# A change to a kernel

A Trainium2 kernel in raw Bass. Each change is traced through the code before it is run; then its result is given, and at the end why.

## The inputs

From the reference program:

~~~python
kernel_name = 'mk_flamingo_gated_d4_seqx_r8_42c45b'
~~~

The reference program's inputs, by name, type and shape:

~~~text
x: float32 [32, 128, 128]
ctx_1024: float32 [32, 128, 128]
mask_Bx1x1xS2_ik0: int32 [32, 1, 1, 128]
mask_1x1xSxS2_ff0: float32 [1, 1, 128, 128]
g_xattn: float32 [4]
g_ffn: float32 [4]
L0_xattn_Wq: float32 [128, 128]
L0_xattn_bq: float32 [128]
L0_xattn_Wk: float32 [128, 128]
L0_xattn_bk: float32 [128]
L0_xattn_Wv: float32 [128, 128]
L0_xattn_bv: float32 [128]
L0_xattn_Wo: float32 [128, 128]
L0_xattn_bo: float32 [128]
L0_ffn_router_w: float32 [8, 128]
L0_ffn_router_b: float32 [8]
L0_ffn_expert_weights: float32 [8, 128, 128]
L1_xattn_w_q: float32 [1024, 128]
L1_xattn_w_k: float32 [1024, 128]
L1_xattn_w_v: float32 [1024, 128]
L1_xattn_w_o: float32 [128, 1024]
L1_ffn_Wr: float32 [128, 8]
L1_ffn_W1: float32 [8, 128, 512]
L1_ffn_b1: float32 [8, 512]
L1_ffn_W2: float32 [8, 512, 128]
L1_ffn_b2: float32 [8, 128]
L2_xattn_Wq: float32 [128, 128]
L2_xattn_bq: float32 [128]
L2_xattn_Wk: float32 [128, 128]
L2_xattn_bk: float32 [128]
L2_xattn_Wv: float32 [128, 128]
L2_xattn_bv: float32 [128]
L2_xattn_Wo: float32 [128, 128]
L2_xattn_bo: float32 [128]
L2_ffn_rW1: float32 [128, 256]
L2_ffn_rb1: float32 [256]
L2_ffn_rW2: float32 [256, 4]
L2_ffn_rb2: float32 [4]
L2_ffn_We1: float32 [4, 128, 512]
L2_ffn_be1: float32 [4, 512]
L2_ffn_We2: float32 [4, 512, 128]
L2_ffn_be2: float32 [4, 128]
L3_xattn_Wq: float32 [128, 128]
L3_xattn_bq: float32 [128]
L3_xattn_Wk: float32 [128, 128]
L3_xattn_bk: float32 [128]
L3_xattn_Wv: float32 [8, 8]
L3_xattn_bv: float32 [8]
L3_xattn_Wo: float32 [128, 8]
L3_xattn_bo: float32 [128]
L3_ffn_w1: float32 [512, 128]
L3_ffn_conv_w: float32 [512, 1, 3]
L3_ffn_conv_b: float32 [512]
L3_ffn_w2: float32 [128, 512]
~~~

## The kernel

This version passes the check below. Parts that the changes do not touch are left out, as marked.

~~~python
import numpy as np
import concourse.bass as bass
from concourse import mybir
from contextlib import ExitStack
F32 = mybir.dt.float32
BF16 = mybir.dt.bfloat16
I32 = mybir.dt.int32
ALU = mybir.AluOpType
ACT = mybir.ActivationFunctionType
X_AXIS = mybir.AxisListType.X
NB, S, D = 32, 128, 128
NP = NB // 2
P = 128
H = 16
DK = D // H
DKW = 64
QUADS = H // 4
LN_EPS = 1e-5
NEG = -1.0e9
NEVER = -1.0e30
def wait(eng, sem, value):
    if isinstance(value, int) and value <= 0:
        return
    eng.wait_ge(sem, value)
# ... lines 25 to 54 left out
class Chain:
    def __init__(self, eng, sem):
        self.eng, self.sem, self.count = eng, sem, 0
    def __call__(self, ins):
        self.count += 1
        ins.then_inc(self.sem, 1)
        self.eng.wait_ge(self.sem, self.count)
def cols(t, b, n):
    return t[:, bass.ds(b * n, n)]
def keep_clock(nc, st, bank, n):
    for _ in range(n):
        nc.tensor.matmul(bank, st.identb[:, :], st.own_rows[:, 0:4, :].rearrange("p b k -> p (b k)"), start=True, stop=True)
class Loads:
    def __init__(self, nc, name):
        self.sem, self.total = nc.alloc_semaphore(f"loaded_{name}"), 0
    def __call__(self, eng, to, source):
        eng.dma_start(to, source).then_inc(self.sem, 16)
        self.total += 16
def weight_tiles(nc, st, sb):
    st.small = {}
# ... lines 75 to 77 left out
        st.small[layer] = dict(w_q=tile("w_q", [P, D]), w_k=tile("w_k", [P, D]), w_v=tile("w_v", [P, D]),
                               w_o=tile("w_o", [P, D]),
                               b_q=tile("b_q", [P, 1]), b_k=tile("b_k", [P, 1]), b_v=tile("b_v", [P, D]),
                               b_o=tile("b_o", [P, D]))
    shared = sb("early_weights_or_value_parts", [P, 3 * GB * QUADS * (4 * 32 + DK)])
    st.v_parts = shared[:, :].bitcast(BF16).rearrange("p (s u k) -> p s u k", s=3, k=4 * 32 + DK)
    st.wide = {n: shared[:, i * H * DKW:(i + 1) * H * DKW] for i, n in enumerate(("w_q", "w_k", "w_v", "w_o"))}
    st.linear = dict(w_e=shared[:, 4 * H * DKW:4 * H * DKW + 8 * D].rearrange("p (e d) -> p e d", d=D), w_r=sb("w_r_f0", [P, 8]),
                     b_r=sb("b_r_f0", [P, 8]))
    st.wide["w_o"] = st.wide["w_o"].rearrange("p (c n) -> p c n", n=D)
    st.capacity = dict(w_r=sb("w_r_f1", [P, 8]), b1=sb("b1_f1", [P, 8, 4]), b2=sb("b2_f1", [P, 8]))
    st.gelu = dict(r_w1=sb("r_w1_f2", [P, 2 * D]), r_w2=sb("r_w2_f2", [P, 2, 4]), r_b1=sb("r_b1_f2", [P, 2]),
                   r_b2=sb("r_b2_f2", [P, 4]), w1=sb("w1_f2", [P, 4, 512]), w2=sb("w2_f2", [P, 4, 4, D]),
                   b1=sb("b1_f2", [P, 16]), b2=sb("b2_f2", [P, 4 * D]))
    spare = sb("conv_weights_or_copies", [P, 8 * 512])
    st.early_spare = shared[:, 0:8 * 512].bitcast(BF16).rearrange("p (n k c) -> p n k c", n=2, k=8)
    st.conv_spare = spare[:, :].bitcast(BF16).rearrange("p (n k c) -> p n k c", n=2, k=8)
    st.conv = dict(w1=spare[:, 0:512], w2=spare[:, 512:1024], taps=spare[:, 1024:2560].rearrange("p (k h) -> p k h", k=3),
                   conv_b=sb("conv_b_f3", [P, 512]), w_tap=spare[:, 2560:4096].rearrange("p (k h) -> p k h", k=3),
                   w2_int=sb("w2_int_f3", [P, 4, D], BF16),
                   bias3=sb("bias3_f3", [P, 512], BF16), out_scale=sb("out_scale_f3", [P, 1]))
    st.loads = {n: Loads(nc, n) for n in ("attn0", "linear", "wide", "capacity", "attn2", "gelu", "attn3", "conv")}
def load_small(st, arg, eng, layer):
# ... lines 101 to 106 left out
    if layer == 3:
        for h in range(H):
            own = slice(h * DK, (h + 1) * DK)
            load(eng, t["w_v"][own, own], arg[pre + "Wv"])
            load(eng, t["b_v"][:, own], arg[pre + "bv"].partition_broadcast(P))
            load(eng, t["w_o"][own, :], arg[pre + "Wo"])
# ... lines 113 to 150 left out
    load(eng, t["taps"][:, :, :].rearrange("p k h -> p (k h)"),
         arg["L3_ffn_conv_w"].rearrange("k h -> (k h)").partition_broadcast(P))
    load(eng, t["conv_b"][:, :], arg["L3_ffn_conv_b"].partition_broadcast(P))
def setup(nc, st, arg):
    with ExitStack() as ctx:
# ... lines 156 to 162 stand in the diff
        def _(sp):
            for c in range(4):
                sp.dma_start(st.x[:, c * chunk * D:(c + 1) * chunk * D].rearrange("p (b d) -> p b d", d=D),
                             arg["x"][c * chunk:(c + 1) * chunk].rearrange("b p d -> p b d")).then_inc(x_in[c], 16)
            sp.wait_ge(w_zero, 1)
            load_small(st, arg, sp, 0)
            load_linear(st, arg, sp)
        @block.gpsimd
        def _(pool):
            nc.gpsimd.memset(st.small[3]["w_v"][:, :], 0.0).then_inc(w_zero, 1)
            nc.gpsimd.memset(st.ident[:, :], 0.0)
# ... lines 174 to 181 stand in the diff
            nc.gpsimd.memset(st.ones_pad[:, 3 * DK:4 * DK], 1.0)
            nc.gpsimd.affine_select(out=st.ident[:, :], in_=st.ident[:, :], compare_op=ALU.not_equal, fill=1.0,
                                    base=0, pattern=[[-1, P]], channel_multiplier=1)
            nc.gpsimd.affine_select(out=st.tri[:, :], in_=st.tri[:, :], compare_op=ALU.is_gt, fill=0.0,
# ... lines 186 to 207 stand in the diff
            act.dma_start(st.gates[:, 4:8], arg["g_ffn"].partition_broadcast(P)).then_inc(g_in, 16)
            act.wait_ge(g_in, 32)
            nc.scalar.activation(st.tanh_g[:, :], st.gates[:, :], ACT.Tanh)
        @block.vector
        def _(dve):
            dve.wait_ge(consts, 1)
            nc.vector.tensor_copy(st.identb[:, :], st.ident[:, :])
# ... lines 215 to 218 left out
            nc.vector.tensor_reduce(st.ident32[:, :], st.ident[:, :].rearrange("p (g t) -> p t g", t=32), axis=X_AXIS, op=ALU.add)
def norm_scalars(nc, st, ctx, tag):
    chain, var_ready, std_ready, rstd_ready = (nc.alloc_semaphore(f"{n}_{tag}")
                                               for n in ("ln_chain", "ln_var", "ln_std", "ln_rstd"))
    s6 = st.stats[:, :].rearrange("p (b s) -> p b s", s=6)
    def on_vector(dve):
        link = Chain(dve, chain)
        t, var = st.ln_tmp, st.ln_var
        link(nc.vector.tensor_tensor(t[:, :], s6[:, :, 1], s6[:, :, 4], ALU.add))
# ... lines 228 to 230 left out
        link(nc.vector.tensor_tensor(var[:, :], s6[:, :, 2], s6[:, :, 5], ALU.add))
        link(nc.vector.tensor_scalar(var[:, :], var[:, :], 1.0 / D, LN_EPS, ALU.mult, ALU.add))
        nc.vector.scalar_tensor_tensor(out=var[:, :], in0=t[:, :], scalar=0.25, in1=var[:, :],
                                       op0=ALU.mult, op1=ALU.add).then_inc(var_ready, 1)
# ... lines 235 to 255 left out
def heads_apart(v_pad, r, odd):
    return v_pad[:, r, :].rearrange("p (u k) -> p u k", u=QUADS)[:, :, 0:128] \
        .rearrange("p u (j c) -> p u j c", c=32)[:, :, :, odd:2 * DK:2]
def attention_small(nc, st, arg, layer, mask=None, select=False):
    GW = GB * S
    KV0, TQ0 = (3, NG) if select else (EARLY, 2)
    with ExitStack() as ctx:
        def sb(n, shape, dt=F32):
            return ctx.enter_context(nc.sbuf_tensor(f"{n}_{layer}", shape, dt))
        def ps(n, width, dt=F32):
            return ctx.enter_context(nc.psum_tensor(f"{n}_{layer}", [P, width], dt))
        def sem(n):
            return nc.alloc_semaphore(f"{n}_{layer}")
        w_q, w_k, w_v, w_o, b_q, b_k, b_v, b_o = (st.small[layer][n] for n in "w_q w_k w_v w_o b_q b_k b_v b_o".split())
        loaded, n_loaded = st.loads[f"attn{layer}"].sem, st.loads[f"attn{layer}"].total
# ... lines 271 to 276 left out
        q_rep, k_rep = ([sb(f"{n}{i}", [P, 8, GW], BF16) for i in range(RING - 1)] + [spare[:, i, :, :]]
                        for i, n in enumerate(("q_rep", "k_rep")))
        v_pad, spread, ones_pad, ones_b, own_rows = st.v_pad, st.spread, st.ones_pad, st.ones_b, st.own_rows
        neg_max, rest = sb("neg_max", [P, 2, H]), sb("rest", [P, H])
# ... lines 281 to 298 left out
        scores = [ps("scores0", 8 * S), ps("scores1", 8 * S)]
# ... lines 300 to 302 left out
        lower, upper = slice(0, GW), slice(GW, 2 * GW)
        def kv_bank(c):
            if c >= KV0:
                return scores[1][:, upper], scores[0][:, upper]
            return (turned[:, lower], turned[:, upper]) if c % 2 == 0 else (heads[0][:, :], heads[1][:, :])
        def tq_bank(c):
            half = upper if c < TQ0 and c % 2 else lower
            return scores[1][:, half], scores[0][:, half]
        ctx_in = [sem(f"ctx_in{i}") for i in range(CR)]
        k_copied, q_copied = ([sem(f"{n}{i}") for i in range(RING)] for n in ("k_copied", "q_copied"))
# ... lines 313 to 316 left out
        s = {n: sem(n) for n in names}
        moved, moved_last = [sem(f"moved{i}") for i in range(DENSE)], [sem(f"moved_last{u}") for u in range(2)]
        s_done, max_done = (s["s0_done"], s["s1_done"]), (s["max0_done"], s["max1_done"])
        ln_vector, ln_scalar = norm_scalars(nc, st, ctx, layer)
        if select:
            topk = query_selection(nc, st, ctx, b_q, squares, own_heads, [heads[h][:, 0:2 * S] for h in range(2)],
                                   scores[1][:, 0:2 * S], scores[0][:, 0:2 * S], dropped)
        block = ctx.enter_context(nc.Block())
        gate = st.tanh_g[:, layer:layer + 1]
        scale = 1.0 / np.sqrt(float(DK))
# ... lines 327 to 344 left out
        def quad_rows(g):
            return slice(32 * g, 32 * g + 32)
# ... lines 347 to 355 left out
        def slots_of(table, part):
            return [slot for slot in range(SLOTS) if table[slot] == part]
# ... lines 358 to 362 left out
        def gather_heads(eng, i, batches=(0, 1), halves=(0, 1)):
            eng.wait_ge(s["both_done"], 2 * i + batches[-1] + 1)
            wait(eng, s["heads_ready"], 2 * (i - DENSE + 1))
            own = slice(batches[0], batches[-1] + 1)
            for half in halves:
                rows = slice(64 * half, 64 * half + 64)
                for odd in range(2):
                    eng.dma_start(dense[rows, i % DENSE, odd, own, :], both[odd:P:2, i % DENSE, half, own, :]) \
# ... lines 371 to 424 left out
        def _(pool):
# ... lines 426 to 428 left out
            def add_bias(c):
# ... lines 430 to 432 left out
                p.tensor_tensor(xg, xg, b_o[:, :].unsqueeze(1).to_broadcast([P, GB, D]), ALU.add).then_inc(s["bias_added"], 1)
# ... lines 434 to 439 left out
            def values_apart(b):
                pool.wait_ge(s["v_ready"], b // GB + 1)
                wait(pool, s["sums_done"], b - 1)
                p.tensor_tensor(heads_apart(v_pad, b % 2, 0), cols(v_all, b % (VR * GB), D).rearrange("p (g j e) -> p g j e", g=QUADS, e=DK),
                                b_v[:, :].rearrange("p (g j e) -> p g j e", g=QUADS, e=DK), ALU.add).then_inc(s["vpad_ready"], 1)
            def split_max(b):
# ... lines 446 to 449 left out
                neg = neg_max[:, b % 2, :].rearrange("p (g j) -> p g j", j=4)
# ... lines 451 to 488 left out
        def _(pe):
# ... lines 490 to 506 left out
            fill = {"t": turn_queries, "q": queries, "k": keys, "v": values}
# ... lines 508 to 543 left out
            def score_heads(to, still, moving, b, pair, stop):
                at = slice(b % GB * S, b % GB * S + S)
                still, moving = still[b // GB % RING], moving[b // GB % RING]
                for j in range(4):
                    for half in range(2):
                        rows = slice(64 * half, 64 * half + 64)
                        last = nc.tensor.matmul(to[:, half * 512 + j * S:half * 512 + (j + 1) * S],
                                                still[rows, 4 * pair + j, at], moving[rows, 4 * pair + j, at],
                                                start=j == 0, stop=stop, skip_group_check=True)
                return last
            def direct(b, pair):
# ... lines 555 to 569 left out
                wait(pe, max_done[pair], b)
# ... lines 571 to 632 left out
            def contexts(b):
# ... lines 634 to 640 left out
                padded = [v_parts[:, part, first:first + QUADS, :].rearrange("p g k -> p (g k)") for part in range(3)]
                for g in range(QUADS):
                    for k, table in enumerate(padded):
                        for j in range(4):
                            nc.tensor.matmul(heads[b % 2][32 * j:32 * j + 32, 0:S],
# ... lines 646 to 648 left out
                                             skip_group_check=True)
            def sums(b):
# ... lines 651 to 658 left out
                nc.tensor.matmul(heads[b % 2][:, S:2 * S], own_rows[:, b % 8, :], dropped[:, b // 8, :],
                                 start=False, stop=True, skip_group_check=True).then_inc(s["sums_done"], 1)
# ... lines 661 to 701 left out
        def _(act):
            ln_scalar(act)
            if mask == "keys":
                rows = arg["key_mask"].rearrange("(b k) -> b k", k=S)
                for g in range(QUADS):
                    act.dma_start(key_int[quad_rows(g), :], rows).then_inc(s["mask_in"], 16)
# ... lines 708 to 711 left out
            def copy_turned(c):
                act.wait_ge(s["xt_done"], c + 1)
                wait(act, s["q_done"], c - 1)
                nc.scalar.activation(xn_t[:, c % 2, :], tq_bank(c)[0], ACT.Copy).then_inc(s["xnt_done"], 1)
# ... lines 716 to 728 left out
            def copy_values(c):
                act.wait_ge(s["v_done"], c + 1)
                wait(act, s["vpad_ready"], GB * (c - VR + 1))
                nc.scalar.activation(value_group(c), kv_bank(c)[1], ACT.Copy).then_inc(s["v_ready"], 1)
            def high_of(name, u, whole, parts):
# ... lines 734 to 736 left out
                nc.scalar.activation(parts[:, u % 2, 0, :], unit(whole, u), ACT.Copy).then_inc(s[name + "_high"], 1)
            def mid_of(name, u, whole, parts):
                act.wait_ge(s[name + "_rest"], u + 1)
                nc.scalar.activation(parts[:, u % 2, 1, :], unit(whole, u), ACT.Copy).then_inc(s[name + "_mid"], 1)
            def high_values(c):
                act.wait_ge(s["v_ready"], c + 1)
                wait(act, s["sums_done"], GB * (c - 1))
                nc.scalar.activation(part_of(c, 0), values_of(c), ACT.Copy).then_inc(s["high_done"], 1)
            def mid_values(c):
                act.wait_ge(s["rest_done"], c + 1)
                nc.scalar.activation(part_of(c, 1), values_of(c), ACT.Copy).then_inc(s["mid_done"], 1)
# ... lines 748 to 797 left out
            def exponents(b, pair):
# ... lines 799 to 803 left out
                nc.scalar.activation(probs[:, b % 2, pair, :], turned[:, :], ACT.Exp, **bias).then_inc(s["exp_done"], 1)
            def copy_shift(b):
# ... lines 806 to 809 left out
                nc.scalar.activation(shift[:, b % 2, :], shift_ps[b % 2], ACT.Copy).then_inc(s["shift_ready"], 1)
            def copy_heads(b):
# ... lines 812 to 817 left out
                nc.scalar.activation(both[:, i % DENSE, :, b % 2, :], heads[b % 2][:, 0:2 * S].rearrange("p (h k) -> p h k", h=2), ACT.Copy).then_inc(s["both_done"], 1)
# ... lines 819 to 842 left out
        def _(dve):
# ... lines 844 to 858 left out
            def add_values(c):
# ... lines 860 to 862 left out
                v.tensor_tensor(value_group(c).rearrange("p (u d) -> p u d", d=D), kv_bank(c)[1].rearrange("p (u d) -> p u d", d=D),
                                b_v[:, :].unsqueeze(1).to_broadcast([P, GB, D]), ALU.add).then_inc(s["v_ready"], 1)
# ... lines 865 to 872 left out
            v.tensor_scalar(scaled_bq[:, :], b_q[:, :], scale, None, ALU.mult).then_inc(s["bq_ready"], 1)
# ... lines 874 to 914 left out
            def maximum(b, pair):
# ... lines 916 to 919 left out
                v.tensor_reduce(neg_max[:, b % 2, 8 * pair:8 * pair + 8], scores[pair][:, :].rearrange("p (h k) -> p h k", k=S),
                                axis=X_AXIS, op=ALU.max, negate=True).then_inc(max_done[pair], 1)
# ... lines 922 to 938 left out
            def add_result(b):
# ... lines 940 to 944 left out
                v.scalar_tensor_tensor(out=xb, in0=result_of(b), scalar=gate, in1=xb, op0=ALU.mult,
                                       op1=ALU.add).then_inc(s["x_done"], 1)
# ... lines 947 to 979 left out
class Feed:
    def __init__(self, nc, st, ctx, tag, banks):
        self.nc, self.st, self.banks = nc, st, banks
        self.xn = ctx.enter_context(nc.sbuf_tensor(f"xn_{tag}", [P, 2, 2 * D], F32))
        self.xn_t = ctx.enter_context(nc.sbuf_tensor(f"xn_t_{tag}", [P, 2, 2 * S], F32))
        self.xn_done, self.xt_done, self.xnt_done = (
            nc.alloc_semaphore(f"{n}_{tag}") for n in ("xn_done", "xt_done", "xnt_done"))
    def vector(self, dve, p, r, base):
        wait(dve, self.xt_done, p + (base - 1))
        self.normalise(p, r).then_inc(self.xn_done, 1)
    def normalise(self, p, r):
        st = self.st
# ... lines 992 to 996 left out
    def tensor(self, pe, p, r, base):
        pe.wait_ge(self.xn_done, p + (base + 1))
        wait(pe, self.xnt_done, p + (base - 1))
# ... lines 1000 to 1003 left out
    def scalar(self, act, p, r, base, out=None):
        act.wait_ge(self.xt_done, p + (base + 1))
        self.nc.scalar.activation(self.xn_t[:, r, :] if out is None else out, self.banks[r][:, 0:2 * S], ACT.Copy) \
            .then_inc(self.xnt_done, 1)
class Router:
    def __init__(self, nc, ctx, tag, n_experts):
        self.nc, self.e, self.tag = nc, n_experts, tag
        def sb(n, width):
            return ctx.enter_context(nc.sbuf_tensor(f"{n}_{tag}", [P, width], F32))
# ... lines 1013 to 1025 left out
    def scalar(self, act):
        act.wait_ge(self.shifted, 1)
        self.nc.scalar.activation(self.left[:, :], self.prob[:, :], ACT.Exp).then_inc(self.exp_done, 1)
# ... lines 1029 to 1058 left out
def linear_experts(nc, st, arg):
    E, EPS = 8, 1e-10
    with ExitStack() as ctx:
        def sb(n, shape, dt=F32):
            return ctx.enter_context(nc.sbuf_tensor(f"{n}_f0", shape, dt))
        def ps(n):
            return ctx.enter_context(nc.psum_tensor(f"{n}_f0", [P, 512], F32))
        def sem(n):
            return nc.alloc_semaphore(f"{n}_f0")
# ... lines 1068 to 1074 left out
        const, logit_done, direct_done, scaled_done, z_done, x_done, weights_done, chain = (
            sem(n) for n in "const logit_done direct_done scaled_done z_done x_done weights_done chain".split())
        summed = [sem("summed0"), sem("summed1")]
        folded = [sem("folded0"), sem("folded1")]
# ... lines 1079 to 1108 left out
        def _(pe):
            pe.wait_ge(st.loads["linear"].sem, st.loads["linear"].total)
# ... lines 1111 to 1141 left out
        def _(act):
# ... lines 1143 to 1146 left out
            def weigh(p, r, half):
                for u in range(2):
                    act.wait_ge(scaled_done, p * 2 + (u + 1))
                    wait(act, x_done, p * 2 + (u - 3))
                    for e in range(4):
                        last = nc.scalar.activation(z[:, r, u, e * D:(e + 1) * D], scaled[r][u][:, e * D:(e + 1) * D], ACT.Copy,
                                                    scale=weight_of(p, u, 4 + e))
# ... lines 1154 to 1156 left out
        def _(dve):
# ... lines 1158 to 1161 left out
            dve.wait_ge(st.loads["linear"].sem, st.loads["linear"].total)
# ... lines 1163 to 1180 left out
            def add_experts(p, r, half):
                for e in range(4):
                    for u in range(2):
# ... lines 1184 to 1188 left out
                        v.scalar_tensor_tensor(out=xb, in0=direct[r][u][:, e * D:(e + 1) * D], scalar=weight_of(p, u, e),
                                               in1=xb, op0=ALU.mult, op1=ALU.add).then_inc(summed[u], 1)
# ... lines 1191 to 1198 left out
def capacity_experts(nc, st, arg):
# ... lines 1200 to 1203 left out
    with ExitStack() as ctx:
        def sb(n, shape, dt=F32):
            return ctx.enter_context(nc.sbuf_tensor(f"{n}_f1", shape, dt))
        def ps(n):
            return ctx.enter_context(nc.psum_tensor(f"{n}_f1", [P, 512], F32))
        def sem(n):
            return nc.alloc_semaphore(f"{n}_f1")
# ... lines 1211 to 1222 left out
        (const, logit_done, sel_done, xs_done, xs_copied, h_done, h_copied, y_done, y_copied, yb_done,
         row_done, row_copied, selg_done, out_done, x_scaled, chain, count_done) = (
            sem(n) for n in "const logit_done sel_done xs_done xs_copied h_done h_copied y_done y_copied "
            "yb_done row_done row_copied selg_done out_done x_scaled chain count_done".split())
        w_sem = [sem(f"w_ring{i}") for i in range(WR)]
# ... lines 1228 to 1253 left out
        def _(pe):
            pe.wait_ge(st.loads["capacity"].sem, st.loads["capacity"].total)
# ... lines 1256 to 1300 left out
            def rows(p, r):
                pe.wait_ge(yb_done, p + 1)
                pe.wait_ge(selg_done, p + 1)
                wait(pe, row_copied, 2 * p - 2)
                for u in range(2):
                    out = bank[2 * r + u]
                    for k in range(2):
                        part = slice((2 * u + k) * EC // 2, (2 * u + k + 1) * EC // 2)
                        nc.tensor.transpose(out[0:EC // 2, k * P:(k + 1) * P], y_pair[:, r, part], st.ident[:, :])
                        last = nc.tensor.transpose(out[0:EC // 2, (2 + k) * P:(3 + k) * P], select_g[:, r, part], st.ident[:, :])
                last.then_inc(row_done, 1)
# ... lines 1312 to 1324 left out
        def _(act):
# ... lines 1326 to 1337 left out
            act.wait_ge(st.loads["capacity"].sem, st.loads["capacity"].total)
# ... lines 1339 to 1347 left out
            def row_copy(p, r, half):
                act.wait_ge(row_done, p + 1)
                wait(act, out_done, p - 1)
                for u in range(2):
                    nc.scalar.activation(y_rows[:, r, u, :, :].rearrange("p a d -> p (a d)"), bank[2 * r + u][0:EC // 2, 0:2 * P],
                                         ACT.Copy)
                    nc.scalar.activation(scatter[:, r, u, :, :].rearrange("p a d -> p (a d)"),
                                         bank[2 * r + u][0:EC // 2, 2 * P:4 * P], ACT.Copy).then_inc(row_copied, 1)
            pairs(act, row_copy, NP)
        @block.vector
        def _(dve):
# ... lines 1359 to 1363 left out
            dve.wait_ge(st.loads["capacity"].sem, st.loads["capacity"].total)
# ... lines 1365 to 1385 left out
            for e in range(E):
                for h in range(2):
                    dve.wait_ge(y_done, 2 * e + h + 1)
                    v.tensor_scalar(y_slots[:, h * NB // 2:(h + 1) * NB // 2, e, :],
                                    bank[4 + h][:, 0:HALF].rearrange("p (b c) -> p b c", c=CAP), b2[:, e:e + 1], None,
                                    ALU.add).then_inc(y_copied, 1)
            def gated_selection(p, r):
# ... lines 1393 to 1395 left out
                v.tensor_tensor(select_g[:, r, :].rearrange("p (e c) -> p e c", c=CAP),
                                select[:, r, :].rearrange("p (e c) -> p e c", c=CAP),
                                cols(gate, p, 2 * E).unsqueeze(2).to_broadcast([P, 2 * E, CAP]), ALU.mult).then_inc(selg_done, 1)
            def residual(p, r):
                dve.wait_ge(out_done, p + 1)
                xp = cols(st.x, p, 2 * D)
                v.tensor_tensor(xp, bank[4 + r][:, 0:2 * D], xp, ALU.add).then_inc(x_scaled, 1)
# ... lines 1403 to 1407 left out
def conv_weights(nc, st, ctx, tot):
    HID = 512
    def sb(n, shape, dt=F32):
        return ctx.enter_context(nc.sbuf_tensor(f"{n}_cw", shape, dt))
    w1, w2, taps, conv_b, w_tap, w2_int, bias3, out_scale = (
        st.conv[n] for n in "w1 w2 taps conv_b w_tap w2_int bias3 out_scale".split())
# ... lines 1414 to 1419 left out
    def vector(dve, link):
        v = nc.vector
        dve.wait_ge(st.loads["conv"].sem, st.loads["conv"].total)
# ... lines 1423 to 1445 left out
def gelu_experts(nc, st, arg):
    E, HID, BLK = 4, 512, 4
    HC, NBLK, BT = HID // P, NB // 4, 4 * S
    with ExitStack() as ctx:
        def sb(n, shape, dt=F32):
            return ctx.enter_context(nc.sbuf_tensor(f"{n}_f2", shape, dt))
        def ps(n):
            return ctx.enter_context(nc.psum_tensor(f"{n}_f2", [P, 512], F32))
        def sem(n):
            return nc.alloc_semaphore(f"{n}_f2")
        r_w1, r_w2, r_b1, r_b2, w1, w2, b1, b2 = (st.gelu[n] for n in "r_w1 r_w2 r_b1 r_b2 w1 w2 b1 b2".split())
        loaded, n_loaded = st.loads["gelu"].sem, st.loads["gelu"].total
# ... lines 1458 to 1464 left out
        (const, xn_copied, r_done, r_gelu, logit_done, h_done, h_gelu, y_done, y_biased, x_sem, chain) = (
            sem(n) for n in "const xn_copied r_done r_gelu logit_done h_done h_gelu y_done y_biased x_sem chain".split())
# ... lines 1467 to 1566 left out
        def _(dve):
# ... lines 1568 to 1578 left out
            def add_block(k):
                for e in range(E):
# ... lines 1581 to 1583 left out
                    v.tensor_tensor(y_sum[:, e % 2, :].rearrange("p (j d) -> p j d", d=D),
                                    yb[e % 2][:, :].rearrange("p (j d) -> p j d", d=D),
                                    b2[:, e * D:(e + 1) * D].unsqueeze(1).to_broadcast([P, BLK, D]), ALU.add).then_inc(y_biased, 1)
# ... lines 1587 to 1589 left out
                    for j in range(BLK):
                        xb = st.x[:, bass.ds(k * BT + j * D, D)]
                        v.scalar_tensor_tensor(out=xb, in0=y_sum[:, e % 2, j * D:(j + 1) * D],
                                               scalar=weight[:, bass.ds(k * BLK * E + (j * E + e), 1)], in1=xb,
                                               op0=ALU.mult, op1=ALU.add).then_inc(x_sem, 1)
# ... lines 1595 to 1600 left out
def quantised_conv(nc, st, arg, out):
# ... lines 1602 to 1606 left out
    with ExitStack() as ctx:
        def sb(n, shape, dt=F32):
            return ctx.enter_context(nc.sbuf_tensor(f"{n}_f3", shape, dt))
        def sem(n):
            return nc.alloc_semaphore(f"{n}_f3")
# ... lines 1612 to 1615 left out
        amax, scale, inv = sb("amax", [P, NB]), sb("scale", [P, NB]), sb("inv", [P, NB])
# ... lines 1617 to 1626 left out
        (const, ln_ready, normed, amax_done, xq_done, xt_done, xqt_done, conv_done, silu_done, hround_done, hint_done, ht_done,
         hintt_done, y_done, x_done, chain, row_chain, scaled, stored) = (
            sem(n) for n in "const ln_ready normed amax_done xq_done xt_done xqt_done conv_done silu_done hround_done hint_done "
# ... lines 1630 to 1637 left out
        def quantise_rows(eng, link, first, end):
            for b in range(first, end):
                last = eng.tensor_scalar(cols(xn_all, b, D), cols(xn_all, b, D), cols(scale, b, 1), MAGIC, ALU.mult, ALU.add)
            link(last)
            own = xn_all[:, first * D:end * D]
            link(eng.tensor_scalar(own, own, MAGIC + LOW, MAGIC + TOP, ALU.max, ALU.min))
# ... lines 1644 to 1675 left out
        def _(pe):
# ... lines 1677 to 1682 left out
            def convolve(b):
# ... lines 1684 to 1687 left out
                nc.tensor.matmul(conv[b % 2][:, :], st.ones_b[:, :], bias3[:, :], start=False, stop=True).then_inc(conv_done, 1)
# ... lines 1689 to 1695 left out
            def turn_hidden(b):
                pe.wait_ge(hint_done, b + 1)
                wait(pe, hintt_done, b - 1)
                for c in range(HC):
                    last = nc.tensor.transpose(ht_ps[b % 2][:, c * S:(c + 1) * S], h_int[:, b % 2, c * P:(c + 1) * P], st.identb[:, :])
# ... lines 1701 to 1711 left out
        def _(act):
            ln_scalar(act)
            act.wait_ge(const, 1)
            def copy_rows(b):
                act.wait_ge(xt_done, b + 1)
                wait(act, conv_done, b - 1)
                nc.scalar.activation(xq_t[:, b % 2, 1:S + 1], xt_ps[b % 2][:, 0:S], ACT.Copy).then_inc(xqt_done, 1)
# ... lines 1719 to 1722 left out
            def to_integers(b):
                act.wait_ge(hround_done, b + 1)
                wait(act, ht_done, b - 1)
                nc.scalar.activation(h_int[:, b % 2, :], h_round[:, b % 2, :], ACT.Copy, bias=-MAGIC).then_inc(hint_done, 1)
            def copy_hidden(b):
                act.wait_ge(ht_done, b + 1)
                wait(act, y_done, b - 1)
                nc.scalar.activation(h_int_t[:, b % 2, :], ht_ps[b % 2][:, 0:HID], ACT.Copy).then_inc(hintt_done, 1)
# ... lines 1731 to 1740 left out
        def _(dve):
# ... lines 1742 to 1745 left out
            def scales(k):
                own = slice(*groups[k])
                link(v.tensor_reduce(amax[:, own], xn_all[:, own.start * D:own.stop * D].rearrange("p (b d) -> p b d", d=D),
                                     axis=X_AXIS, op=ALU.max, apply_absolute_value=True))
                link(v.tensor_scalar(inv[:, own], amax[:, own], 1e-5, 1.0 / TOP, ALU.max, ALU.mult))
                return v.reciprocal(scale[:, own], inv[:, own])
# ... lines 1752 to 1754 left out
            def quantise(b):
                r = b % 2
                dve.wait_ge(silu_done, b + 1)
                link(v.tensor_reduce(hmax[:, r:r + 1], act_h[:, r, :], axis=X_AXIS, op=ALU.max, apply_absolute_value=True))
# ... lines 1759 to 1761 left out
                link(v.tensor_scalar(h_round[:, r, :], act_h[:, r, :], hscale[:, r:r + 1], MAGIC, ALU.mult, ALU.add))
# ... lines 1763 to 1766 left out
            def residual(b):
# ... lines 1768 to 1770 left out
                v.scalar_tensor_tensor(out=xb, in0=y_ps[b % 2][:, 0:D], scalar=hout[:, b % 4:b % 4 + 1], in1=xb, op0=ALU.mult,
                                       op1=ALU.add).then_inc(x_done, 1)
# ... lines 1773 to 1789 left out
def attention_wide(nc, st, arg):
    layer, PAIR, OCT = 1, 2 * DKW, 2
    NO, CH = NB * OCT, 4
    with ExitStack() as ctx:
        def sb(n, shape, dt=F32):
            return ctx.enter_context(nc.sbuf_tensor(f"{n}_{layer}", shape, dt))
        def ps(n, width):
            return ctx.enter_context(nc.psum_tensor(f"{n}_{layer}", [P, width], F32))
        def sem(n):
            return nc.alloc_semaphore(f"{n}_{layer}")
        w_q, w_k, w_v, w_o = (st.wide[n] for n in ("w_q", "w_k", "w_v", "w_o"))
        ctx_t, xn, xn_t = sb("ctx_t", [P, 2, 2 * S]), sb("xn", [P, 2, 2 * D]), sb("xn_t", [P, 2, 2 * S])
        q_t, k_t = sb("q_t", [P, 2, 2 * CH, 2 * S]), sb("k_t", [P, 2, 2 * CH, 2 * S])
        v_sb = sb("v_sb", [P, 4, OCT, 8 * DKW])
# ... lines 1804 to 1809 stand in the diff
        names = ("xn_done made_done act_kept dve_kept s_done max_done exp_done inv_done prob_done t_done pt_done pv_done "
                 "heads_done acc_done x_done").split()
        s = {n: sem(n) for n in names}
        ctx_in = [sem("ctx_in0"), sem("ctx_in1")]
        ln_vector, ln_scalar = norm_scalars(nc, st, ctx, layer)
        block = ctx.enter_context(nc.Block())
        gate = st.tanh_g[:, layer:layer + 1]
        scale = 1.0 / float(np.sqrt(DKW))
# ... lines 1818 to 1822 left out
        def kept_count(f):
            group, place = divmod(f, NF)
            own = kept_by[place]
            return own, group * kept_by.count(own) + kept_by[:place + 1].count(own)
# ... lines 1827 to 1831 left out
        def await_kept(eng, f):
            if f >= 0:
                own, count = kept_count(f)
                eng.wait_ge(s[own + "_kept"], count)
        def real(n):
            return 0 <= n < NO
        def rows(h):
            return slice(h * DKW, (h + 1) * DKW)
# ... lines 1840 to 1847 left out
        def _(pool):
            for n in range(NO):
                for h in range(2):
                    pool.wait_ge(s["inv_done"], 2 * n + h + 1)
                    p4 = probs[:, n % 2, h, :].rearrange("p (c k) -> p c k", k=S)
                    nc.gpsimd.tensor_tensor(p4, p4, inverse[:, n % 2, CH * h:CH * h + CH].unsqueeze(2).to_broadcast([P, CH, S]),
                                            ALU.mult).then_inc(s["prob_done"], 1)
        @block.tensor
        def _(pe):
            pe.wait_ge(st.loads["wide"].sem, st.loads["wide"].total)
            keep_clock(nc, st, y_ps[:, :], 8)
            def make(f):
                group, place = divmod(f, NF)
                kind, part = order[place]
                r, out = group % 2, made[f % 2]
# ... lines 1863 to 1882 left out
                last.then_inc(s["made_done"], 1)
            def score(n):
                if not real(n):
                    return
                b, o = divmod(n, OCT)
                group, u = divmod(b, 2)
# ... lines 1889 to 1905 stand in the diff
                    return
                b, o = divmod(n, OCT)
                pe.wait_ge(s["pt_done"], 2 * n + 2)
                await_kept(pe, place_of(b // 2, "v", 2 * (b % 2) + o))
                wait(pe, s["heads_done"], n)
                for c in range(CH):
                    for h in range(2):
                        first = (2 * c + h) * DKW
                        last = nc.tensor.matmul(heads[rows(h), c * S:(c + 1) * S], v_sb[:, b % 4, o, first:first + DKW],
                                                probs_t[:, n % 2, :, (CH * h + c) * DKW:(CH * h + c + 1) * DKW], start=True, stop=True)
                last.then_inc(s["pv_done"], 1)
            def project_out(n):
# ... lines 1918 to 1923 left out
                for c in range(CH):
                    last = nc.tensor.matmul(y_ps[:, 0:D], heads_t[:, n % 2, c * S:(c + 1) * S], w_o[:, CH * o + c, :],
                                            start=(o == 0 and c == 0), stop=(o == OCT - 1 and c == CH - 1))
                last.then_inc(s["acc_done"], 1)
            def turn(n):
# ... lines 1929 to 1931 left out
                for h in range(2):
                    pe.wait_ge(s["prob_done"], 2 * n + h + 1)
                    for c in range(CH):
                        for r in range(2):
                            at = r * 512 + (CH * h + c) * DKW
                            last = nc.tensor.transpose(scores[n % 2][:, at:at + DKW], probs[rows(r), n % 2, h, c * S:(c + 1) * S],
                                                       st.ident[rows(r), rows(r)])
# ... lines 1939 to 1950 left out
        def _(act):
            ln_scalar(act)
            def keep(f):
# ... lines 1954 to 1957 left out
                act.wait_ge(s["made_done"], f + 1)
                if kind == "x":
                    if group >= 2:
                        act.wait_ge(s["made_done"], place_of(group - 2, "q", 3) + 1)
                    last = nc.scalar.activation(xn_t[:, group % 2, :], made[f % 2][:, 0:2 * S], ACT.Copy)
# ... lines 1963 to 1969 stand in the diff
                    return
                act.wait_ge(s["pv_done"], n + 1)
                wait(act, s["acc_done"], n - 1)
                nc.scalar.activation(heads_t[:, n % 2, :], heads[:, :], ACT.Copy).then_inc(s["heads_done"], 1)
# ... lines 1974 to 1985 stand in the diff
                todo = fills(n)
                for f in todo[:2]:
                    keep(f)
                context_copy(n - 1)
                exponents(n + 1, 0)
# ... lines 1991 to 1994 left out
        def _(dve):
# ... lines 1996 to 2007 left out
            def keep(f):
# ... lines 2009 to 2020 left out
                v.tensor_copy(to, made[f % 2][:, :]).then_inc(s["dve_kept"], 1)
            def copy_turned(n, h):
                if not real(n):
                    return
                dve.wait_ge(s["t_done"], 2 * n + h + 1)
                wait(dve, s["pv_done"], n - 1)
                v.tensor_copy(probs_t[:, n % 2, h, :], scores[n % 2][:, h * 512:h * 512 + 512]).then_inc(s["pt_done"], 1)
            def maximum(n):
                if not real(n):
# ... lines 2030 to 2037 stand in the diff
                dve.wait_ge(s["exp_done"], 2 * n + h + 1)
                wait(dve, s["prob_done"], 2 * (n - 2) + h + 1)
                v.reciprocal(inverse[:, n % 2, CH * h:CH * h + CH], row_sum[:, n % 2, CH * h:CH * h + CH]) \
                    .then_inc(s["inv_done"], 1)
            def add_result(b):
                dve.wait_ge(s["acc_done"], OCT * (b + 1))
                xb = cols(st.x, b, D)
                v.scalar_tensor_tensor(out=xb, in0=y_ps[:, 0:D], scalar=gate, in1=xb, op0=ALU.mult, op1=ALU.add) \
# ... lines 2046 to 2069 left out
def query_selection(nc, st, ctx, b_q, squares, own_heads, norm_ps, turned_ps, rank_ps, dropped):
    def sb(n, shape):
        return ctx.enter_context(nc.sbuf_tensor(f"{n}_sel", shape, F32))
# ... lines 2073 to 2076 left out
    q2_done, norm_done, norm_read, turned_in, turned_out, tie_done, rank_done, chosen, masked, chain = (
        nc.alloc_semaphore(f"{n}_sel") for n in
        "q2_done norm_done norm_read turned_in turned_out tie_done rank_done chosen masked chain".split())
    rounds, last_of = (TOP_QUERIES - 1) // 8, (TOP_QUERIES - 1) % 8
    turn_at = {-1: 0, 8: 1}
    def norms(pe, c):
        pe.wait_ge(q2_done, c + 1)
        if c == 0:
            pe.wait_ge(masked, 2)
# ... lines 2086 to 2117 left out
    def start(dve):
        v = nc.vector
        v.memset(own_heads[:, :], 0.0).then_inc(masked, 1)
        dve.wait_ge(masked, 1)
        for r in range(2):
            last = v.tensor_reduce(own_heads[:, 7 * H:8 * H].rearrange("p (a r j) -> p r a j", a=2, r=2)[:, r],
                                   st.ident[:, 64 * r:64 * r + 64].rearrange("p (d a j) -> p a j d", a=2, j=4),
                                   axis=X_AXIS, op=ALU.add)
        last.then_inc(masked, 1)
    def vector(dve):
# ... lines 2128 to 2134 left out
        def next_eight(half, k):
            source = [norm[:, 2 * half + i, :] if k == 0 else rest[:, i, (k - 1) % 2, :] for i in range(2)]
            link([v.max(top8[:, i, :], source[i]) for i in range(2)][-1])
            if k < rounds:
                link([v.match_replace(rest[:, i, k % 2, :], top8[:, i, :], source[i], NEVER) for i in range(2)][-1])
        def limits(half):
            limit = [top8[:, i, last_of:last_of + 1] for i in range(2)]
            link([v.tensor_scalar(above[:, i, :], norm[:, 2 * half + i, :], limit[i], None, ALU.is_gt) for i in range(2)][-1])
            link(v.tensor_reduce(count[:, :], above[:, :, :], axis=X_AXIS, op=ALU.add))
            link(v.tensor_scalar(count[:, :], count[:, :], -1.0, float(TOP_QUERIES), ALU.mult, ALU.add))
# ... lines 2145 to 2150 left out
        def ranks(half):
            dve.wait_ge(rank_done, half + 1)
            link(v.tensor_tensor(equal[:, :, :], rank_ps.rearrange("p (i q) -> p i q", q=S), equal[:, :, :], ALU.is_lt))
            link(v.tensor_tensor(above[:, :, :], above[:, :, :], equal[:, :, :], ALU.add))
            v.tensor_scalar(dropped[:, 2 * half:2 * half + 2, :], above[:, :, :], -BIG, BIG, ALU.mult, ALU.add).then_inc(chosen, 1)
# ... lines 2156 to 2179 left out
def program(nc, arg, out, stages=8):
    st = Persistent()
    with ExitStack() as ctx:
        def sb(n, shape, dt=F32):
            return ctx.enter_context(nc.sbuf_tensor(n, shape, dt))
        st.x = sb("x_state", [P, NB * D])
        st.stats = sb("ln_stats", [P, NB * 6])
        st.mean, st.rstd = sb("ln_mean", [P, NB]), sb("ln_rstd", [P, NB])
# ... lines 2188 to 2194 stand in the diff
        st.spread, st.ones_b = sb("spread", [P, 2, 4 * (S + 1)], BF16), sb("ones_b", [P, P], BF16)
        st.own_rows = sb("own_rows", [P, 8, P], BF16)
        weight_tiles(nc, st, sb)
        with nc.cleanup_on_exit():
            setup(nc, st, arg)
# ... lines 2200 to 2236 left out
def laid_out(name, a):
# ... lines 2238 to 2241 left out
    if name == "mask_1x1xSxS2_ff0":
        a = np.concatenate([np.roll(a if i < 2 else a.T, -32 * i, axis=0) for i in range(4)], axis=1)
# ... lines 2244 to 2263 left out
~~~

## The check

Each version is built for the chip and then run in the instruction-level simulator with its race detector on. The run must end, and the outputs must be finite and agree with the reference within bounds. A version can fail by a data race, a semaphore race, a deadlock, NaN or inf, wrong values, a read of memory that it has not written, or a refusal by the build. The simulator fills memory that was never written with NaN and refuses most reads of bytes that still belong to an earlier tile.

## Change 1, to the kernel above

~~~diff
--- before.py
+++ after.py
@@ -156,7 +156,7 @@
         def sem(n):
             return nc.alloc_semaphore(n)
         x_in, g_in, zeroed, consts = [sem(f"x_in{c}") for c in range(4)], sem("g_in"), sem("zeroed"), sem("consts")
-        w_zero, swapped = sem("w_zero"), sem("swapped")
+        w_zero = sem("w_zero")
         block = ctx.enter_context(nc.Block())
         chunk = NB // 4
         @block.sync
@@ -174,8 +174,7 @@
             nc.gpsimd.memset(st.tri[:, :], 1.0)
             nc.gpsimd.memset(st.ones[:, :], 1.0)
             nc.gpsimd.memset(st.row0[:, :], 1.0)
-            nc.gpsimd.memset(st.causal[:, :], 0.0)
-            nc.gpsimd.memset(st.causal_swapped[:, :], 0.0)
+            nc.gpsimd.memset(st.future[:, :], 0.0)
             nc.gpsimd.memset(st.own_rows[:, :, :], 0.0)
             nc.gpsimd.memset(st.ones_pad[:, :], 0.0).then_inc(zeroed, 1)
             pool.wait_ge(zeroed, 1)
@@ -186,22 +185,14 @@
                                     base=0, pattern=[[1, P]], channel_multiplier=-1)
             nc.gpsimd.affine_select(out=st.row0[:, :], in_=st.row0[:, :], compare_op=ALU.is_ge, fill=0.0,
                                     base=0, pattern=[[0, P]], channel_multiplier=-1)
-            nc.gpsimd.affine_select(out=st.causal[:, :], in_=st.causal[:, :], compare_op=ALU.is_ge, fill=NEVER,
+            nc.gpsimd.affine_select(out=st.future[:, :], in_=st.future[:, :], compare_op=ALU.is_ge, fill=-NEVER,
                                     base=0, pattern=[[-1, P]], channel_multiplier=1).then_inc(consts, 1)
             own = st.own_rows[:, :, :].rearrange("p b (j g e) -> p b j g e", j=4, g=4)
             nc.gpsimd.affine_select(out=own, in_=own, compare_op=ALU.not_equal, fill=1.0, base=0,
                                     pattern=[[-H, 8], [-1, 4], [-4, 4], [0, DK]], channel_multiplier=1)
             nc.gpsimd.memset(st.v_pad[:, :, :], 0.0)
             nc.gpsimd.memset(st.spread[:, :, :], 0.0)
-            nc.gpsimd.memset(st.ones_b[:, :], 1.0).then_inc(swapped, 1)
-            for half in range(2):
-                pool.wait_ge(swapped, half + 1)
-                if half == 0:
-                    nc.gpsimd.memset(heads_apart(st.v_pad, 0, 1), 1.0)
-                    nc.gpsimd.memset(heads_apart(st.v_pad, 1, 1), 1.0)
-                rows = slice(half * 64, half * 64 + 64)
-                nc.gpsimd.affine_select(out=st.causal_swapped[rows, :], in_=st.causal_swapped[rows, :], compare_op=ALU.is_ge,
-                                        fill=NEVER, base=64 - 64 * half, pattern=[[-1, P]], channel_multiplier=1).then_inc(swapped, 1)
+            nc.gpsimd.memset(st.ones_b[:, :], 1.0)
         @block.scalar
         def _(act):
             act.dma_start(st.gates[:, 0:4], arg["g_xattn"].partition_broadcast(P)).then_inc(g_in, 16)
@@ -1804,6 +1795,7 @@
         neg_max, row_sum, inverse = (sb(n, [P, 2, 8]) for n in ("neg_max", "row_sum", "inverse"))
         probs, probs_t = sb("probs", [P, 2, 2, CH * S]), sb("probs_t", [P, 2, 2, CH * S])
         heads_t = sb("heads_t", [P, 2, CH * S])
+        masked = sb("masked", [P, 2, 2 * CH * S])
         scores = [ps("scores0", 2 * CH * S), ps("scores1", 2 * CH * S)]
         made = [ps("made0", 512), ps("made1", 512)]
         heads, y_ps = ps("heads", CH * S), ps("y_ps", CH * S)
@@ -1889,17 +1881,12 @@
                 await_kept(pe, place_of(group, "k", 3))
                 await_kept(pe, place_of(group, "q", 3))
                 wait(pe, s["pt_done"], 2 * n - 2)
-                for h, table in enumerate((st.causal, st.causal_swapped)):
-                    for r in range(2):
-                        nc.tensor.matmul(scores[n % 2][rows((r + h) % 2), h * 512:h * 512 + 512], st.identb[rows(r), rows(r)],
-                                         table[rows(r), :].unsqueeze(1).to_broadcast([DKW, CH, S]), start=True, stop=False,
-                                         skip_group_check=True)
                 for c in range(CH):
                     for h in range(2):
                         last = nc.tensor.matmul(scores[n % 2][:, h * 512 + c * S:h * 512 + (c + 1) * S],
                                                 q_t[rows(h), group % 2, CH * o + c, u * S:(u + 1) * S],
                                                 k_t[rows(h), group % 2, CH * o + c, u * S:(u + 1) * S],
-                                                start=False, stop=(c == CH - 1), skip_group_check=True)
+                                                start=(c == 0), stop=(c == CH - 1), skip_group_check=True)
                 last.then_inc(s["s_done"], 1)
             def contexts(n):
                 if not real(n):
@@ -1963,7 +1950,7 @@
                 else:
                     wait(act, s["s_done"], 4 * (group - 1))
                     last = nc.scalar.activation(q_t[:, group % 2, 2 * part:2 * part + 2, :].rearrange("p c q -> p (c q)"),
-                                                made[f % 2][:, :], ACT.Copy, scale=scale)
+                                                made[f % 2][:, :], ACT.Copy, scale=-scale)
                 last.then_inc(s["act_kept"], 1)
             def context_copy(n):
                 if not real(n):
@@ -1974,12 +1961,12 @@
             def exponents(n, h):
                 if not real(n):
                     return
-                act.wait_ge(s["max_done"], n + 1)
+                act.wait_ge(s["max_done"], 2 * n + h + 1)
                 wait(act, s["t_done"], 2 * (n - 2) + h + 1)
                 for c in range(CH):
                     i = CH * h + c
                     last = nc.scalar.activation(probs[:, n % 2, h, c * S:(c + 1) * S],
-                                                scores[n % 2][:, i * S:(i + 1) * S], ACT.Exp,
+                                                masked[:, n % 2, i * S:(i + 1) * S], ACT.Exp, scale=-1.0,
                                                 bias=neg_max[:, n % 2, i:i + 1], accum_out=row_sum[:, n % 2, i:i + 1])
                 last.then_inc(s["exp_done"], 1)
             for n in range(-4, NO + 1):
@@ -2030,8 +2017,12 @@
                     return
                 dve.wait_ge(s["s_done"], n + 1)
                 wait(dve, s["exp_done"], 2 * (n - 2) + 2)
-                v.tensor_reduce(neg_max[:, n % 2, :], scores[n % 2][:, :].rearrange("p (h k) -> p h k", k=S),
-                                axis=X_AXIS, op=ALU.max, negate=True).then_inc(s["max_done"], 1)
+                for h in range(2):
+                    for i in range(CH * h, CH * h + CH):
+                        own = slice(i * S, (i + 1) * S)
+                        last = v.tensor_tensor_reduce(out=masked[:, n % 2, own], in0=scores[n % 2][:, own], in1=st.future[:, :], scale=1.0,
+                                                      scalar=3.0e38, op0=ALU.add, op1=ALU.min, accum_out=neg_max[:, n % 2, i:i + 1])
+                    last.then_inc(s["max_done"], 1)
             def invert(n, h):
                 if not real(n):
                     return
@@ -2188,7 +2179,7 @@
         st.ln_tmp, st.ln_var = sb("ln_tmp", [P, NB]), sb("ln_var", [P, NB])
         st.ident, st.identb = sb("ident", [P, P]), sb("identb", [P, P], BF16)
         st.ones, st.tri = sb("ones", [P, P]), sb("tri", [P, P])
-        st.row0, st.causal, st.causal_swapped = (sb(n, [P, P], BF16) for n in ("row0", "causal", "causal_swapped"))
+        st.row0, st.future = sb("row0", [P, P], BF16), sb("future", [P, P])
         st.ident32 = sb("ident32", [P, 32])
         st.gates, st.tanh_g = sb("gates", [P, 8]), sb("tanh_g", [P, 8])
         st.v_pad, st.ones_pad = sb("v_pad", [P, 2, QUADS * APART]), sb("ones_pad", [P, 32 + 3 * DK], BF16)
~~~

### Trace

1. Hunks in order.
- Setup semaphores: `swapped` is gone.
- Setup memsets: `causal` and `causal_swapped` are replaced by `future`.
- Setup selects: `future` takes fill `-NEVER` = 1e30. The loop over `half` goes, and with it the `swapped` waits, the `causal_swapped` selects, and two memsets of `heads_apart(st.v_pad, 0/1, 1)` to 1.0.
- `attention_wide` buffers: new `masked` [P, 2, 1024] F32.
- `score`: the mask matmuls are gone; `start=(c == 0)` on two PSUM banks of `scores[n % 2]`.
- ACT `keep`: q is scaled by `-scale`.
- `exponents`: waits `max_done` at 2n+h+1, reads `masked`, scale -1.0.
- `maximum`: eight `tensor_tensor_reduce` per n, two increments of `max_done`.
- `program`: `row0` bf16 and `future` F32, both [P, P].

2. Setup ordering of `future`. Its memset precedes `memset(ones_pad, 0.0).then_inc(zeroed, 1)`, then `pool.wait_ge(zeroed, 1)`, then the in-place affine select, which increments `consts`. Could a Q7 core still be writing a memset when the select starts? No: `zeroed` is incremented by a later memset on the same engine, and Pool waits for it before the select, so the memset of `future` is complete. `dve.wait_ge(consts, 1)` still has its one increment. The first reader of `future` is in the later block of `attention_wide`. Closed. A `swapped` or `causal` use inside the omitted lines cannot be judged.

3. Mask values. Pattern [-1, P] with channel multiplier 1 gives p - k. Where p - k >= 0 the 0.0 stays; elsewhere 1e30 is filled. The old table had -1e30 at the same places. The old swapped table had, in rows 0 to 63, base 64, so causal rows 64 to 127, and the matmul sent them to output rows 64 to 127. Both halves therefore had queries in natural order, and one table `future` serves both. Closed.

4. Sign algebra. ACT now keeps q times -scale, so scores = -s. `masked` = -s + future, and the running `ALU.min` from 3.0e38 gives min(-s) = -max(s) over allowed keys. The exponent is -1.0 * masked + neg_max = s - max(s). A future key gives about -1e30, so exp is 0. The diagonal is always allowed, so row sums are at least 1. Closed for the wide layer.

5. PSUM accumulation in `score`. For h = 0, c = 0 writes columns 0 to 127 of bank 0 with start true; for h = 1, c = 0 writes columns 512 to 639 in the other bank. c = 1 to 3 use start false on columns whose bits the first matmul cleared. The Trainium skill's PSUM page says such a matmul overwrites where the bit is clear. No two groups share a bank before their starts, so every column holds one product. Closed.

6. Semaphore counts. `maximum(0)` brings `max_done` to 1 after `i` = 0 to 3 and 2 after `i` = 4 to 7. `exponents(0, 0)` waits 1, `exponents(0, 1)` waits 2. For n = 10: 21 and 22. Last, n = NO - 1 = 63: 127 and 128; 128 increments are made. All increments come from one engine queue in order. Closed.

7. Reuse of `masked` and `neg_max`. `maximum(2)` writes slot 0 after `exp_done` >= 2, which both exponents of n = 0 give. n = 1 takes slot 1. Does PE overwrite scores too early? `turn(n)` for h = 0 writes both banks (`at = r * 512 + ...`) after `prob_done` >= 2n+1. That needs `inv_done` and `exp_done` for h = 0, which now needs only the first half of `maximum(n)`. The second half reads bank 1 on DVE. The reciprocal behind `inv_done` is a DVE instruction; with both reductions inside `maximum(n)`, an `invert(n, 0)` issued after it comes later on a strict FIFO. The DVE schedule lines are left out; an invert between the two halves is impossible since both are in one function, and an invert issued before `maximum(n)` would wait on an exponent that needs it. Closed as far as printed.

8. Operands. in0 is PSUM F32, in1 SBUF F32, output SBUF F32: one PSUM tensor input, which VectorE may take. Each in0 slice of 128 floats stays in one bank. The SBUF growth is 8 KiB in this phase plus a little in `program`; the total cannot be formed.

9. The removed loop also held `memset(heads_apart(st.v_pad, 0, 1), 1.0)` and the same for slot 1. What did those bytes serve? `heads_apart` takes columns `odd:2 * DK:2` of each 32: even columns 0, 2, ..., 14 for odd = 0, odd columns 1, 3, ..., 15 for odd = 1. `values_apart(b)` writes only `heads_apart(v_pad, b % 2, 0)`, the values plus bias. So a v_pad column triple was value, one, value, one. A matmul with these as stationary puts a head's context on even output rows and the sum of the probabilities on odd rows.

10. Is the interleave really consumed so? `copy_heads` copies `heads[b % 2][:, 0:2 * S]` to `both`, and `gather_heads` moves `both[odd:P:2, ...]` to `dense[rows, i % DENSE, odd, own, :]` for odd in 0 and 1. Even partitions become dense plane 0, odd partitions plane 1, in matching order. That is numerator beside denominator for each context element. The division itself is in omitted lines, but the placement leaves no other evident meaning for constant-one columns.

11. Does anything else write the ones? After the change, v_pad gets `memset(st.v_pad[:, :, :], 0.0)` and, in the printed code, only the odd = 0 writes. `ones_pad[:, 3 * DK:4 * DK]` is a different tensor, with eight contiguous ones; its layout matches the contiguous `v_parts` tables, which put contexts in `heads[.., 0:S]`, while the sums of that path are in `heads[:, S:2S]`. It does not fill v_pad. So the odd columns read 0.0: written, hence no uninitialised read.

12. Consequence. In a small attention layer using `values_apart`, each odd row is the sum over keys of prob * 0 = 0. A reciprocal or division by that plane gives inf, and inf times a nonzero context is inf, or NaN where the context is 0. Projection through `w_o` mixes inf of both signs to NaN, and `add_result` puts it into `st.x`. The failure needs no particular schedule. No wait refers to the lost memsets, so nothing stops first.

13. Weighing. The wide-layer rewrite holds in algebra, banks and counts. The certain fault is collateral: the ones columns of `v_pad` vanished with the swapped-mask loop, leaving zero softmax denominators. A space refusal cannot be excluded, and finite wrong values would need a guarded denominator in the omitted lines. The forecast is a non-finite value on the small-attention path.

Verdict before the run: it produces NaN or inf (chance of passing: 4 in 100).

### Result

The version produced NaN or inf.

~~~text
NonfiniteError: inverse_0 has 16384 nonfinite elements, 100%
~~~

## Trying a fix

Steps 9 to 12 found it: the removed `half` loop also wrote the ones into the odd `v_pad` columns. `inverse_0` belongs to layer 0; its 16384 nonfinite elements, 100%, fit reciprocals of zero sums. Both memsets must return, ordered after the zeroing of `v_pad`.

~~~diff
--- before.py
+++ after.py
@@ -157,5 +157,5 @@
             return nc.alloc_semaphore(n)
         x_in, g_in, zeroed, consts = [sem(f"x_in{c}") for c in range(4)], sem("g_in"), sem("zeroed"), sem("consts")
-        w_zero = sem("w_zero")
+        w_zero, v_zeroed = sem("w_zero"), sem("v_zeroed")
         block = ctx.enter_context(nc.Block())
         chunk = NB // 4
@@ -193,5 +193,8 @@
             nc.gpsimd.memset(st.v_pad[:, :, :], 0.0)
             nc.gpsimd.memset(st.spread[:, :, :], 0.0)
-            nc.gpsimd.memset(st.ones_b[:, :], 1.0)
+            nc.gpsimd.memset(st.ones_b[:, :], 1.0).then_inc(v_zeroed, 1)
+            pool.wait_ge(v_zeroed, 1)
+            for r in range(2):
+                nc.gpsimd.memset(heads_apart(st.v_pad, r, 1), 1.0)
         @block.scalar
         def _(act):
~~~

Both slots of `v_pad` get their ones again, after a wait on an increment that follows the zeroing, as in the passing kernel. `v_zeroed` has one increment and one wait, and takes the place of `swapped`. No buffer is added. The remaining risk is in the wide layer, which the first fault kept from running: the split `max_done`, and `turn` writing both banks of `scores` while only DVE order covers the second half of `maximum`. Chance of passing: 85 in 100.

The patched version passed the check.

The run confirms the restored ones, and the wide layer now passes in the simulator; the patched version was not run on a chip. The patch cures the fault and keeps the whole mask change. The wait on `v_zeroed`, the old wait under a new name, was not tested alone. "Only DVE order covers" and the reciprocals guess at left-out lines: 1929 to 1931 in `turn` may hold another wait, and the `inverse` lines are not printed.

## Why change 1 failed

The rule is arithmetic from the code: a softmax denominator that a matmul forms through columns of ones needs those ones, and a zero fill in their place gives a sum of 0 whatever the schedule. Before the change, two memsets in the loop over `half`, behind its wait on `swapped`, laid the ones over the zeroed `v_pad`. A chip would compute zero denominators too (not run).

The trace in hindsight. The forecast was right, and by the real cause. Steps 9 to 12 decided it.
Step 8 is false in "plus a little in `program`": three bf16 tables took 3 * 256 = 768 bytes per partition, and `row0` with `future` takes 256 + 512 = 768, so that growth is zero.
Step 9 is false in "column triple": it lists four columns.
The use of the odd plane as a divisor in steps 10 and 12 rested on left-out lines; the message and the passing run support it. The patched version keeps the whole wide-layer rewrite and `masked`, which settles the space doubt of steps 8 and 13 and, for the simulator, the left-out DVE schedule of step 7.

To carry over. When a mask table and its setup loop are removed, list every other buffer that the loop initialises, and trace each to its reader; here a constant-one fill in `v_pad` supplied the softmax denominators of another layer.
